# A change to a kernel

A Trainium2 kernel in Tile. Each change is traced through the code before it is run; then its result is given, and at the end why.

## The inputs

From the reference program:

~~~python
kernel_name = 'mk_perceiver_d1_seqx_r8_d5b9d4'
~~~

The reference program's inputs, by name, type and shape:

~~~text
x: float32 [16, 64, 256]
ctx_2048: float32 [16, 1601, 256]
L0_xattn_ln_w: float32 [256]
L0_xattn_ln_b: float32 [256]
L0_xattn_wq: float32 [2048, 256]
L0_xattn_wq_scale: float32 []
L0_xattn_q_in_scale: float32 [256]
L0_xattn_wqx: float32 [2048, 256]
L0_xattn_wqx_scale: float32 []
L0_xattn_qx_in_scale: float32 [256]
L0_xattn_wk: float32 [1024, 256]
L0_xattn_wk_scale: float32 []
L0_xattn_k_in_scale: float32 [256]
L0_xattn_wv: float32 [1024, 256]
L0_xattn_wv_scale: float32 []
L0_xattn_v_in_scale: float32 [256]
L0_xattn_w_kv_x: float32 [2048, 256]
L0_xattn_qln_w: float32 [128]
L0_xattn_qln_b: float32 [128]
L0_xattn_kln_w: float32 [128]
L0_xattn_kln_b: float32 [128]
L0_xattn_qxln_w: float32 [128]
L0_xattn_qxln_b: float32 [128]
L0_xattn_kxln_w: float32 [128]
L0_xattn_kxln_b: float32 [128]
L0_xattn_wproj: float32 [256, 4096]
L0_xattn_proj_w_scale: float32 []
L0_xattn_proj_in_scale: float32 []
L0_xattn_proj_smooth: float32 [4096]
L0_attn_attn_norm_w: float32 [256]
L0_attn_ffn_norm_w: float32 [256]
L0_attn_qkv_w: float32 [768, 256]
L0_attn_o_w: float32 [256, 256]
L0_attn_ffn_up_w: float32 [1024, 256]
L0_attn_ffn_down_w: float32 [256, 512]
L0_ffn_gate_w: float32 [704, 256]
L0_ffn_up_w: float32 [704, 256]
L0_ffn_down_w: float32 [256, 704]
L0_ffn_gate_s: float32 [704]
L0_ffn_up_s: float32 [704]
L0_ffn_down_s: float32 [256]
~~~

## The kernel

This version passes the check below.

~~~python
import heapq
import itertools
import math
from contextlib import ExitStack
import numpy as np
import concourse.bacc as bacc
import concourse.bass as bass
import concourse.tile as tile
from concourse import bass_isa, mybir
from concourse.bass_utils import run_bass_kernel_spmd
from concourse.masks import make_identity
F32 = mybir.dt.float32
F32R = mybir.dt.float32r
BF16 = mybir.dt.bfloat16
U16 = mybir.dt.uint16
AF = mybir.ActivationFunctionType
ALU = mybir.AluOpType
AX = mybir.AxisListType
PSUM = bass.MemoryType.PSUM
P = 128
B, S, H = 16, 64, 256
T = 1601
NH, G, D = 16, 8, 128
NT = B * S // P
NP = 4
NC = (T + P - 1) // P
TAIL = T - (NC - 1) * P
EPS = 1e-5
FP8_MAX = 448.0
INTER = 704
CHUNKS = [(0, 128), (128, 128), (256, 128), (384, 128), (512, 96), (608, 96)]
C_ATT = 1.0 / math.sqrt(D)
ROUND = 1.5 * 2.0**23
MASKED = -1e30
SCHEDULE = {
    0: (-9, [4, 11, 18, 25], [-1, 1, 14, 21]),
    1: (26, [36, 47, 58, 71], [40, 51, 62, 74]),
}
_COLS = {}
_N = 0
for _name, _w in [
    ("ln_w", 2), ("ln_b", 2), ("s_q", 2), ("s_k", 2), ("s_v", 2), ("s_qx", 2), ("smooth", 32),
    ("qln_w", 1), ("qln_b", 1), ("kln_w", 1), ("kln_b", 1), ("qxln_w", 1), ("qxln_b", 1), ("kxln_w", 1), ("kxln_b", 1),
    ("gate_s", 6), ("up_s", 6), ("wq_s", 1), ("wk_s", 1), ("wv_s", 1), ("wqx_s", 1), ("p_in", 1), ("p_w", 1),
]:
    _COLS[_name] = slice(_N, _N + _w)
    _N += _w
NCOL = _N
def body(tc, ctx, a):
    nc = tc.nc
    V, A, PE, GP = nc.vector, nc.scalar, nc.tensor, nc.gpsimd
    const = ctx.enter_context(tc.tile_pool(name="const", bufs=1))
    small = ctx.enter_context(tc.tile_pool(name="small", bufs=8))
    wp = ctx.enter_context(tc.tile_pool(name="wp", bufs=7))
    ctxp = ctx.enter_context(tc.tile_pool(name="ctxp", bufs=4))
    kp = ctx.enter_context(tc.tile_pool(name="kp", bufs=2))
    pp = ctx.enter_context(tc.tile_pool(name="pp", bufs=5))
    qp = ctx.enter_context(tc.tile_pool(name="qp", bufs=2))
    one = ctx.enter_context(tc.tile_pool(name="one", bufs=1))
    dram = ctx.enter_context(tc.tile_pool(name="dram", bufs=2, space=bass.MemoryType.DRAM))
    ps_mm = ctx.enter_context(tc.tile_pool(name="ps_mm", bufs=2, space=PSUM))
    ps_tr = ctx.enter_context(tc.tile_pool(name="ps_tr", bufs=2, space=PSUM))
    ps_s = ctx.enter_context(tc.tile_pool(name="ps_s", bufs=2, space=PSUM))
    ps_acc = ctx.enter_context(tc.tile_pool(name="ps_acc", bufs=1, space=PSUM))
    def tr_tile(name, dt=F32):
        return ps_tr.tile([P, 512], dt, tag="tr", name=name)
    def s_tile(name):
        return ps_s.tile([P, 512], F32, tag="s", name=name)
    heap, count = [], itertools.count()
    def spawn(step, rank, gen):
        heapq.heappush(heap, (step, rank, next(count), gen))
    def at(step, rank, fn):
        def once():
            fn()
            yield 1
        spawn(step, rank, once())
    def run():
        while heap:
            step, rank, _, gen = heapq.heappop(heap)
            wait = next(gen, None)
            if wait is not None:
                heapq.heappush(heap, (step + wait, rank, next(count), gen))
    xs_in = a["x"].rearrange("(i p) h -> i p h", p=P)
    xr = [const.tile([P, H], F32, tag=f"x{i}", name=f"x{i}") for i in range(NT)]
    nc.scalar.dma_start(out=xr[0], in_=xs_in[0])
    vec = const.tile([P, NCOL], F32, tag="vec", name="vec")
    nc.scalar.dma_start(out=vec, in_=a["vec"])
    w_kvT = a["w_kv_x"].rearrange("(k p) o -> p k o", p=P)
    wkx = const.tile([P, 2, 1024], F32, tag="wkx", name="wkx")
    def col(name, j=0):
        s = _COLS[name].start + j
        return vec[:, s : s + 1]
    ident = const.tile([P, P], F32, tag="ident", name="ident")
    make_identity(nc, ident)
    identb = const.tile([P, P], BF16, tag="identb", name="identb")
    V.tensor_copy(identb, ident)
    nhalf = const.tile([P, 8], F32, tag="nhalf", name="nhalf")
    GP.memset(nhalf, -0.5)
    rsc = const.tile([P, 40], F32, tag="rsc", name="rsc")
    s0 = _COLS["s_q"].start
    V.reciprocal(rsc, vec[:, s0 : s0 + 40])
    w0 = _COLS["wq_s"].start
    wsq = const.tile([P, 4], F32, tag="wsq", name="wsq")
    V.tensor_tensor(wsq, vec[:, w0 : w0 + 4], vec[:, w0 : w0 + 4], ALU.mult)
    pscale = const.tile([P, 1], F32, tag="pscale", name="pscale")
    V.tensor_tensor(pscale, col("p_in"), col("p_w"), ALU.mult)
    rows = const.tile([P, 3, H], F32, tag="rows", name="rows")
    shp = const.tile([P, 32 + 8 + P], F32, tag="shp", name="shp")
    rope, hmask, cmask = shp[:, 0:32], shp[:, 32:40], shp[:, 40 : 40 + P]
    tern = dram.tile([P, 3072], BF16, tag="tern", name="tern", bufs=1)
    wmean = const.tile([P, 3], F32, tag="wmean", name="wmean")
    def more_constants():
        for i in range(1, NT):
            nc.sync.dma_start(out=xr[i], in_=xs_in[i])
        nc.sync.dma_start(out=rows, in_=a["rows"].partition_broadcast(P))
        nc.sync.dma_start(out=shp, in_=a["shapes"])
    def rsqrt(out, in_, scale, g):
        n = in_.shape[0]
        ve = small.tile([P, 8], F32, tag="ve", name="ve")
        if scale is None:
            GP.tensor_scalar(ve[:n, :g], in_, EPS, None, ALU.add)
        else:
            GP.tensor_scalar(ve[:n, :g], in_, scale, EPS, ALU.mult, ALU.add)
        GP.tensor_tensor(out, ve[:n, :g], nhalf[:n, :g], ALU.pow)
    def norm_stats(src, g, w, scale=None, scale_sq=None):
        st = small.tile([P, 4, 6], F32, tag="st", name="st")
        mv = small.tile([P, 4, 2], F32, tag="mv", name="mv")
        rs = small.tile([P, 4], F32, tag="rs", name="rs")
        for j in range(g):
            V.bn_stats(st[:, j, :], src[:, j * w : (j + 1) * w])
            V.bn_aggr(mv[:, j, :], st[:, j, :])
        rsqrt(rs[:, :g], mv[:, :g, 1], None if scale is None else scale_sq, g)
        if scale is not None:
            GP.tensor_scalar(rs[:, :g], rs[:, :g], scale, None, ALU.mult)
        return mv, rs
    def norm_apply(out, src, stats, g, w):
        mv, rs = stats
        for j in range(g):
            V.tensor_scalar(
                out[:, j * w : (j + 1) * w], src[:, j * w : (j + 1) * w],
                mv[:, j, 0:1], rs[:, j : j + 1], ALU.subtract, ALU.mult,
            )
    def quant_tile():
        return qp.tile([P, 512], F32, tag="q_y", name="q_y")
    def fp8_round(y, emit):
        n = y.shape[1]
        yb = qp.tile([P, 512], BF16, tag="q_yb", name="q_yb")[:, :n]
        V.tensor_scalar(yb, y, FP8_MAX, -FP8_MAX, ALU.min, ALU.max)
        e = qp.tile([P, 512], U16, tag="q_e", name="q_e", bufs=1)[:, :n]
        V.tensor_single_scalar(e, yb.bitcast(U16), 0x7F80, ALU.bitwise_and)
        m = qp.tile([P, 512], BF16, tag="q_m", name="q_m", bufs=1)[:, :n]
        V.tensor_scalar(m, e.bitcast(BF16), 2.0**-6, 1.5 * 2.0**20, ALU.max, ALU.mult)
        V.tensor_tensor(y, yb, m, ALU.add)
        emit(y, m)
    def piece(name, *parts):
        t = wp.tile([P, 1024], F32, tag="w", name=name)
        for view, src in parts:
            nc.sync.dma_start(out=view(t), in_=src)
        return t
    def cols_of(name, o, n):
        return a[name].rearrange("(k p) o -> p k o", p=P)[:, :, o : o + n]
    def v2(t):
        return t.rearrange("p (k o) -> p k o", k=2)
    def raw_piece(kind, p):
        if kind in ("wq", "wqx"):
            return piece(kind, (v2, cols_of(kind, 512 * p, 512)))
        if kind == "wkv":
            return piece(
                kind, (lambda t: v2(t)[:, :, 0:256], cols_of("wk", 256 * p, 256)),
                (lambda t: v2(t)[:, :, 256:512], cols_of("wv", 256 * p, 256)),
            )
        return piece(
            "wproj",
            (lambda t: t.rearrange("p (f o) -> p f o", f=4),
             a["wproj"][512 * p : 512 * (p + 1), :].rearrange("(f p) o -> p f o", p=P)),
        )
    halves = {}
    def split(kind, p):
        raw = raw_piece(kind, p)
        yield 2
        cols = {"wq": [("s_q", 0, 512)], "wqx": [("s_qx", 0, 512)], "wkv": [("s_k", 0, 256), ("s_v", 256, 256)]}
        for name, o, n in cols.get(kind, []):
            for k in range(2):
                w = v2(raw)[:, k, o : o + n]
                V.tensor_scalar(w, w, col(name, k), None, ALU.mult)
        hi = wp.tile([P, 1024], F32R, tag="w", name="w_hi")
        A.copy(hi, raw)
        lo = wp.tile([P, 1024], F32R, tag="w", name="w_lo")
        V.tensor_tensor(lo, raw, hi.bitcast(F32), ALU.subtract)
        yield 1
        d = [dram.tile([P, 1024], F32, tag=f"{kind}{p}{e}", name=f"{kind}_{e}", bufs=1) for e in range(2)]
        for e, t in enumerate((hi, lo)):
            nc.sync.dma_start(out=d[e], in_=t.bitcast(F32))
        halves[kind, p] = d
    def weights(kind, p):
        out = []
        for d in halves[kind, p]:
            t = wp.tile([P, 1024], F32R, tag="w", name=kind)
            nc.sync.dma_start(out=t.bitcast(F32), in_=d)
            out.append(t)
        return out
    def to_cat(y, exact):
        cat = qp.tile([P, 4, P], F32R if exact else F32, tag="cat", name="cat")
        def emit(t, m):
            for g in range(2):
                V.tensor_tensor(
                    cat[:, 2 * g : 2 * g + 2, :].rearrange("p h (b s) -> p b h s", b=2),
                    t[:, 256 * g : 256 * (g + 1)].rearrange("p (b h s) -> p b h s", b=2, h=2),
                    m[:, 256 * g : 256 * (g + 1)].rearrange("p (b h s) -> p b h s", b=2, h=2), ALU.subtract,
                )
        fp8_round(y, emit)
        return cat
    def project_out(i, cat, ws):
        po = s_tile("po_p")
        for h in range(4):
            for e, w in enumerate(ws):
                PE.matmul(
                    po[:, 0:H], lhsT=cat[:, h, :], rhs=w[:, h * H : (h + 1) * H],
                    start=h + e == 0, stop=h == 3 and e == len(ws) - 1,
                )
        V.scalar_tensor_tensor(xr[i], po[:, 0:H], pscale, xr[i], ALU.mult, ALU.add)
    xqs, qxs = {}, {}
    def ln_tile(i):
        st = norm_stats(xr[i], 1, H)
        yield 1
        hid = one.tile([P, H], F32, tag="hid", name="hid")
        norm_apply(hid, xr[i], st, 1, H)
        st = norm_stats(hid, 1, H)
        yield 1
        norm_apply(hid, hid, st, 1, H)
        yield 1
        tr = tr_tile("tr_x")
        for k in range(2):
            PE.transpose(tr[:, k * P : (k + 1) * P], hid[:, k * P : (k + 1) * P], ident)
        lnT = one.tile([P, 2, P], F32, tag="hid", name="lnT")
        for k in range(2):
            V.tensor_scalar(lnT[:, k, :], tr[:, k * P : (k + 1) * P], col("ln_w", k), col("ln_b", k), ALU.mult, ALU.add)
        xqs[i] = [None] * 4
        for v, name in [(3, "s_qx"), (0, "s_q"), (1, "s_k"), (2, "s_v")]:
            yield 1
            y = quant_tile()[:, 0:256]
            for k in range(2):
                V.tensor_scalar(
                    y[:, k * P : (k + 1) * P], lnT[:, k, :], rsc[:, 2 * v + k : 2 * v + k + 1], None, ALU.mult
                )
            xv = one.tile([P, 2, P], F32R if i else F32, tag=f"xq{v}", name=f"xq{v}")
            def emit(t, m, xv=xv, name=name):
                V.tensor_tensor(xv.rearrange("p k t -> p (k t)"), t, m, ALU.subtract)
                for k in range(0 if i else 2):
                    V.tensor_scalar(xv[:, k, :], xv[:, k, :], col(name, k), None, ALU.mult)
            fp8_round(y, emit)
            xqs[i][v] = xv
    def project(out, xq, ws, o, n):
        for k in range(2):
            for e, w in enumerate(ws):
                PE.matmul(
                    out, lhsT=xq[:, k, :], rhs=v2(w)[:, k, o : o + n],
                    start=k + e == 0, stop=k == 1 and e == len(ws) - 1,
                )
    def heads(xq, ws, scale, scale_sq, lw, lb, out_t):
        ps = s_tile("ps_q")
        project(ps, xq, ws, 0, 512)
        qn = qp.tile([P, 512], F32, tag="qn", name="qn")
        A.copy(qn, ps)
        yield 1
        st = norm_stats(qn, 4, D, scale=scale, scale_sq=scale_sq)
        yield 1
        norm_apply(qn, qn, st, 4, D)
        yield 1
        tr = tr_tile("tr_q")
        for h in range(4):
            PE.transpose(tr[:, h * P : (h + 1) * P], qn[:, h * P : (h + 1) * P], ident)
        A.activation(
            out_t().rearrange("p b h s -> p h b s"), tr.rearrange("p (h b s) -> p h b s", h=4, b=2),
            AF.Identity, bias=lb, scale=lw,
        )
    def queries(i, p):
        ws = weights("wqx", p) if i else [raw_piece("wqx", p)]
        yield 3
        if p % 2 == 0:
            qxs[i, p // 2] = qp.tile([P, 2, 8, S], F32, tag="qx", name="qx")
        out = qxs[i, p // 2]
        yield from heads(
            xqs[i][3], ws, col("wqx_s"), wsq[:, 3:4], col("qxln_w"), col("qxln_b"),
            lambda: out[:, :, 4 * (p % 2) : 4 * (p % 2) + 4, :],
        )
    def self_attention(i, p):
        st = {}
        w_q = weights("wq", p) if i else [raw_piece("wq", p)]
        yield 1
        w_kv = weights("wkv", p) if i else [raw_piece("wkv", p)]
        yield 2
        xq = xqs[i]
        def q_tile():
            st["qT"] = one.tile([P, 2, 4, S], F32, tag="qT", name="qT")
            return st["qT"]
        q = heads(xq[0], w_q, col("wq_s"), wsq[:, 0:1], col("qln_w"), col("qln_b"), q_tile)
        next(q)
        yield 1
        ps = s_tile("ps_kv")
        for v in range(2):
            project(ps[:, 256 * v : 256 * (v + 1)], xq[1 + v], w_kv, 256 * v, 256)
        kn = one.tile([P, 256], F32, tag="kn1", name="kn1")
        A.copy(kn, ps[:, 0:256])
        vs = one.tile([P, 256], F32, tag="vs1", name="vs1")
        A.activation(vs, ps[:, 256:512], AF.Copy, scale=col("wv_s"))
        next(q)
        yield 1
        next(q)
        stats = norm_stats(kn, 2, D, scale=col("wk_s"), scale_sq=wsq[:, 1:2])
        yield 1
        next(q, None)
        norm_apply(kn, kn, stats, 2, D)
        yield 1
        tr = tr_tile("tr_k")
        for g in range(2):
            PE.transpose(tr[:, g * P : (g + 1) * P], kn[:, g * P : (g + 1) * P], ident)
        kT = one.tile([P, 2, P], F32, tag="kT1", name="kT1")
        A.activation(
            kT, tr[:, 0:256].rearrange("p (g t) -> p g t", g=2), AF.Identity, bias=col("kln_b"), scale=col("kln_w")
        )
        yield 1
        sc = s_tile("sc1")
        qT = st["qT"]
        for g in range(2):
            for b in range(2):
                j = 2 * g + b
                PE.matmul(
                    sc[:, j * S : (j + 1) * S], lhsT=qT[:, b, 2 * g : 2 * g + 2, :].rearrange("p h s -> p (h s)"),
                    rhs=kT[:, g, b * S : (b + 1) * S], start=True, stop=True,
                )
        mx = small.tile([P, 4], F32, tag="mx", name="mx")
        V.reduce_max(mx, sc[:, 0:256].rearrange("p (j t) -> p j t", j=4), axis=AX.X)
        nb = small.tile([P, 4], F32, tag="nb", name="nb")
        V.tensor_scalar(nb, mx, -C_ATT, None, ALU.mult)
        pr = one.tile([P, 4, S], F32, tag="pr1", name="pr1")
        sm = small.tile([P, 4], F32, tag="sm", name="sm")
        for j in range(4):
            A.activation(
                pr[:, j, :], sc[:, j * S : (j + 1) * S], AF.Exp, bias=nb[:, j : j + 1], scale=C_ATT,
                accum_out=sm[:, j : j + 1],
            )
        yield 1
        rv = small.tile([P, 4], F32, tag="rv", name="rv")
        V.reciprocal(rv, sm)
        V.tensor_tensor(pr, pr, rv.unsqueeze(2).to_broadcast([P, 4, S]), ALU.mult)
        yield 1
        tr = tr_tile("tr_p")
        for g in range(2):
            PE.transpose(tr[:, g * P : (g + 1) * P], pr[:, 2 * g : 2 * g + 2, :].rearrange("p j t -> p (j t)"), ident)
        pT = one.tile([P, 2, P], F32, tag="pT1", name="pT1")
        V.tensor_copy(pT, tr[:, 0:256].rearrange("p (g q) -> p g q", g=2))
        w_p = weights("wproj", p) if i else [raw_piece("wproj", p)]
        yield 1
        y = quant_tile()
        y5 = y.rearrange("p (g b h s) -> p b g h s", g=2, b=2, h=2)
        po = [s_tile(f"po_s{b}") for b in range(2)]
        for g in range(2):
            for b in range(2):
                PE.matmul(
                    po[b][:, g * P : (g + 1) * P], lhsT=vs[b * S : (b + 1) * S, g * D : (g + 1) * D],
                    rhs=pT[b * S : (b + 1) * S, g, :], start=True, stop=True,
                )
        r4 = rsc[:, 8 + 4 * p : 12 + 4 * p].rearrange("p (g h) -> p g h", g=2)
        for b in range(2):
            V.tensor_tensor(
                y5[:, b], po[b][:, 0:256].rearrange("p (g h s) -> p g h s", g=2, h=2),
                r4.unsqueeze(3).to_broadcast([P, 2, 2, S]), ALU.mult,
            )
        cat = to_cat(y, i > 0)
        yield 2
        project_out(i, cat, w_p)
    def rows_of(c):
        return P if c < NC - 1 else TAIL
    pairs = {}
    def unit(i, hh, bb, base):
        b = 2 * i + bb
        st = {"cxT": {}, "cxN": {}, "ps": {}, "ss": {}, "rs": {}, "kn": {}, "kT": {}, "P": {}, "pT": {}}
        pair = pairs.setdefault((i, hh), {})
        def load_T(c):
            t0 = c * P
            n = min(256, T - t0)
            t = ctxp.tile([P, 2, 256], F32, tag="ctxT", name="ctxT")
            nc.sync.dma_start(out=t[:, :, :n], in_=a["ctx"][b].rearrange("(k p) t -> p k t", p=P)[:, :, t0 : t0 + n])
            st["cxT"][c // 2] = t
        def load_N(c):
            n = rows_of(c)
            t = ctxp.tile([P, H], F32, tag="ctxN", name="ctxN")
            nc.sync.dma_start(out=t[:n, :], in_=a["ctx_n"][b][c * P : c * P + n, :])
            st["cxN"][c] = t
        def project(c):
            n, o = rows_of(c), (c % 2) * P
            ps = ps_mm.tile([P, 512], F32, tag="mm", name="ps_k")
            for k in range(2):
                PE.matmul(
                    ps[:n, :], lhsT=st["cxT"][c // 2][:, k, o : o + n], rhs=wkx[:, k, 512 * hh : 512 * (hh + 1)],
                    start=k == 0, stop=k == 1,
                )
            sq = one.tile([P, 512], F32, tag="sq", name="sq")
            A.activation(sq[:n], ps[:n], AF.Square)
            st["ps"][c], st["ss"][c] = ps, sq
        def squares(c):
            n = rows_of(c)
            ss = small.tile([P, 4], F32, tag="ss", name="ss")
            V.reduce_sum(ss[:n], st["ss"].pop(c)[:n].rearrange("p (g d) -> p g d", g=4), axis=AX.X)
            rs = small.tile([P, 4], F32, tag="rsx", name="rsx")
            rsqrt(rs[:n], ss[:n], 1.0 / D, 4)
            st["rs"][c] = rs
        def normalise(c):
            n, ps, rs = rows_of(c), st["ps"].pop(c), st["rs"].pop(c)
            kn = one.tile([P, 512], F32, tag="kn", name="kn", bufs=2)
            V.tensor_tensor(
                kn[:n].rearrange("p (g d) -> p g d", g=4), ps[:n].rearrange("p (g d) -> p g d", g=4),
                rs[:n].unsqueeze(2).to_broadcast([n, 4, D]), ALU.mult,
            )
            st["kn"][c] = kn
        def transpose_k(c):
            n, j = rows_of(c), c // 4
            kn = st["kn"].pop(c)
            if j not in st["kT"]:
                if j < 3:
                    st["kT"][j] = kp.tile([P, 4, 512], F32, tag="kT", name="kT")
                else:
                    st["kT"][j] = kp.tile([P, 4, TAIL], F32, tag="kTt", name="kTt")
            tr = tr_tile("tr_kx")
            for g in range(4):
                PE.transpose(tr[:, g * P : g * P + n], kn[:n, g * D : (g + 1) * D], ident[:n, :n])
            o = (c % 4) * P
            A.activation(
                st["kT"][j][:, :, o : o + n], tr.rearrange("p (g t) -> p g t", g=4)[:, :, 0:n],
                AF.Identity, bias=col("kxln_b"), scale=col("kxln_w"),
            )
        def score(j, g):
            w = 512 if j < 3 else TAIL
            if j not in st["P"]:
                if j < 3:
                    st["P"][j] = pp.tile([P, 4, 512], F32, tag="P", name="P")
                else:
                    st["P"][j] = pp.tile([P, 4, TAIL], F32, tag="Pt", name="Pt", bufs=2)
            if "mx" not in st:
                st["mx"] = small.tile([P, 4, 4], F32, tag="mxx", name="mxx")
                st["sm"] = small.tile([P, 4, 4], F32, tag="smx", name="smx")
            ps = s_tile("s")
            PE.matmul(
                ps[:, :w], lhsT=qxs[i, hh][:, bb, 2 * g : 2 * g + 2, :].rearrange("p h s -> p (h s)"),
                rhs=st["kT"][j][:, g, :w], start=True, stop=True,
            )
            V.tensor_scalar(
                st["P"][j][:, g, :], ps[:, :w], C_ATT, None, ALU.mult, ALU.max, accum_out=st["mx"][:, g, j : j + 1]
            )
        def maximum():
            st["nb"] = small.tile([P, 4], F32, tag="nbx", name="nbx")
            V.tensor_reduce(st["nb"], st["mx"], AX.X, ALU.max, negate=True)
        def exponent(j, g):
            pj = st["P"][j][:, g, :]
            A.activation(pj, pj, AF.Exp, bias=st["nb"][:, g : g + 1], accum_out=st["sm"][:, g, j : j + 1])
        def sums():
            rv = small.tile([P, 4], F32, tag="rvx", name="rvx")
            V.reduce_sum(rv, st["sm"], axis=AX.X)
            V.reciprocal(rv, rv)
            d = dram.tile([4, P], F32, tag="rvd", name="rvd")
            nc.sync.dma_start(out=d.rearrange("g q -> q g"), in_=rv)
            st["rvd"] = d
        def sums_in():
            d = st["rvd"]
            if bb == 0:
                pair["rvb"] = one.tile([P, 4, 2, P], F32, tag="rvb", name="rvb")
            nc.sync.dma_start(out=pair["rvb"][:, :, bb, :], in_=d.partition_broadcast(P))
        def transpose_p(c):
            n, j, o = rows_of(c), c // 4, (c % 4) * P
            tr = tr_tile("tr_px")
            for g in range(4):
                PE.transpose(tr[:n, g * P : (g + 1) * P], st["P"][j][:, g, o : o + n], ident)
            pT = one.tile([P, 512], F32, tag="pT", name="pT", bufs=2)
            if c % 2:
                V.tensor_copy(pT[:n], tr[:n])
            else:
                A.copy(pT[:n], tr[:n])
            st["pT"][c] = pT
        def accumulate(c):
            n = rows_of(c)
            if c == 0:
                st["acc"] = [ps_acc.tile([P, 512], F32, tag=f"acc{k}", name=f"acc{k}") for k in range(2)]
            pT, cx = st["pT"].pop(c), st["cxN"].pop(c)
            for k in range(2):
                PE.matmul(st["acc"][k], lhsT=cx[:n, k * P : (k + 1) * P], rhs=pT[:n], start=c == 0, stop=c == NC - 1)
            if c == NC - 1:
                if bb == 0:
                    pair["pc"] = one.tile([P, 2, 4, 2, P], F32, tag="pc", name="pc")
                A.copy(pair["pc"][:, 0, :, bb, :], st["acc"][0].rearrange("p (g q) -> p g q", g=4))
                V.tensor_copy(pair["pc"][:, 1, :, bb, :], st["acc"][1].rearrange("p (g q) -> p g q", g=4))
        for c in range(NC):
            if c % 2 == 0:
                at(base + c - 5, 0, lambda c=c: load_T(c))
            at(base + c, 2, lambda c=c: project(c))
            at(base + c, 8, lambda c=c: squares(c))
            at(base + c + 1, 1, lambda c=c: normalise(c))
            at(base + c + 2, 3, lambda c=c: transpose_k(c))
            at(base + c + 18, 0, lambda c=c: load_N(c))
            at(base + c + 20, 4, lambda c=c: transpose_p(c))
            at(base + c + 21, 5, lambda c=c: accumulate(c))
        for g in range(4):
            for j in range(3):
                at(base + 4 * j + 6 + g, 6, lambda j=j, g=g: score(j, g))
            at(base + 16 + g // 2, 7, lambda g=g: score(3, g))
            at(base + 18 + g // 2, 4.5, lambda g=g: exponent(0, g))
            at(base + 20 + g, 4.5, lambda g=g: exponent(1, g))
            at(base + 24 + g, 4.5, lambda g=g: exponent(2, g))
            at(base + 28 + g // 2, 4.5, lambda g=g: exponent(3, g))
        at(base + 18, 1, maximum)
        at(base + 31, 7, sums)
        at(base + 33, 7, sums_in)
    def pair_out(i, hh):
        pair = pairs[i, hh]
        wv = piece("wvx", (v2, w_kvT[:, :, 1024 + 512 * hh : 1536 + 512 * hh]))
        yield 1
        w_p = [weights("wproj", 4 + 2 * hh)]
        yield 1
        w_p.append(weights("wproj", 5 + 2 * hh))
        yield 1
        cats = []
        for gp in range(2):
            po = s_tile("po_x")
            for g2 in range(2):
                g = 2 * gp + g2
                for k in range(2):
                    PE.matmul(
                        po[:, g2 * 256 : (g2 + 1) * 256], lhsT=v2(wv)[:, k, g * D : (g + 1) * D],
                        rhs=pair["pc"][:, k, g].rearrange("p b q -> p (b q)"), start=k == 0, stop=k == 1,
                    )
            y = quant_tile()
            V.tensor_tensor(y, po, pair["rvb"][:, 2 * gp : 2 * gp + 2].rearrange("p g b q -> p (g b q)"), ALU.mult)
            for g2 in range(2):
                h0 = 24 + 8 * hh + 4 * gp + 2 * g2
                yg = y[:, g2 * 256 : (g2 + 1) * 256].rearrange("p (b h s) -> p b h s", b=2, h=2)
                V.tensor_tensor(yg, yg, rsc[:, h0 : h0 + 2].unsqueeze(1).unsqueeze(3).to_broadcast([P, 2, 2, S]), ALU.mult)
            cats.append(to_cat(y, True))
            yield 1
        project_out(i, cats[0], w_p[0])
        yield 1
        project_out(i, cats[1], w_p[1])
    def ternary():
        dn = a["ffn_down_w"].rearrange("(k p) o -> p k o", p=P)
        q0, o0 = cols_of("qkv_w", 0, 768), cols_of("o_w", 0, H)
        jobs = [
            (3 * H * H, [(0, q0[:, 0, :], None), (768, q0[:, 1, :], None)]),
            (H * H, [(1536, o0, 2)]),
            (512 * H, [(2048, dn, 4)]),
        ]
        for j, (n, parts) in enumerate(jobs):
            ws_ = []
            for _, src, k in parts:
                w = {0: 768, 1: 512, 2: 1024}[j]
                def view(t, w=w, k=k):
                    return t[:, :w] if k is None else t[:, :w].rearrange("p (k o) -> p k o", k=k)
                ws_.append(piece("wt", (view, src))[:, :w])
            yield 2
            asum = small.tile([P, 2], F32, tag="asum", name="asum")
            for e, w in enumerate(ws_):
                V.tensor_reduce(asum[:, e : e + 1], w, AX.X, ALU.add, apply_absolute_value=True)
            if len(ws_) == 2:
                V.tensor_tensor(asum[:, 0:1], asum[:, 0:1], asum[:, 1:2], ALU.add)
            tot = small.tile([P, 1], F32, tag="tot", name="tot")
            GP.partition_all_reduce(tot, asum[:, 0:1], P, bass_isa.ReduceOp.add)
            yield 1
            V.tensor_scalar(wmean[:, j : j + 1], tot, 1.0 / n, 1e-5, ALU.mult, ALU.max)
            ws = small.tile([P, 1], F32, tag="ws", name="ws")
            V.reciprocal(ws, wmean[:, j : j + 1])
            for (o, _, _), w in zip(parts, ws_):
                V.tensor_scalar(w, w, ws, 1.0, ALU.mult, ALU.min)
                V.tensor_scalar(w, w, -1.0, ROUND, ALU.max, ALU.add)
                q = wp.tile([P, 2048], BF16, tag="w", name="tq")[:, : w.shape[1]]
                V.tensor_scalar(q, w, ROUND, None, ALU.subtract)
                yield 1
                nc.sync.dma_start(out=tern[:, o : o + w.shape[1]], in_=q)
    def ternary_piece(o, n):
        t = wp.tile([P, 2048], BF16, tag="w", name="tern_w")[:, :n]
        nc.sync.dma_start(out=t, in_=tern[:, o : o + n])
        return t
    def b1(name, dt=F32):
        return one.tile([P, 256 if dt == F32 else 512], dt, tag="b1", name=name, bufs=4)
    def b2(name):
        return one.tile([P, 512], F32, tag="b2", name=name, bufs=3)
    def b2b(name):
        return one.tile([P, 512], F32, tag="b2b", name=name, bufs=2)
    def rmsnorm(src, wrow, name):
        sq = b1("sq3")
        ss = small.tile([P, 1], F32, tag="ss3", name="ss3")
        A.activation(sq, src, AF.Square, accum_out=ss)
        rs = small.tile([P, 1], F32, tag="rs1", name="rs1")
        rsqrt(rs, ss, 1.0 / H, 1)
        yield 1
        h = b1(name)
        V.scalar_tensor_tensor(h, src, rs, wrow, ALU.mult, ALU.mult)
        return h
    def act_quant(src, w, j):
        am = small.tile([P, 1], F32, tag="am", name="am")
        V.tensor_reduce(am, src, AX.X, ALU.max, apply_absolute_value=True)
        V.tensor_scalar(am, am, 1e-5, None, ALU.max)
        sc = small.tile([P, 1], F32, tag="asc", name="asc")
        V.reciprocal(sc, am)
        V.tensor_scalar(sc, sc, 127.0, None, ALU.mult)
        f = small.tile([P, 1], F32, tag="fsc", name="fsc")
        V.tensor_scalar(f, am, wmean[:, j : j + 1], 1.0 / 127.0, ALU.mult, ALU.mult)
        u = b2("aq_u")
        V.tensor_scalar(u[:, :w], src, sc, 127.0, ALU.mult, ALU.min)
        V.tensor_scalar(u[:, :w], u[:, :w], -128.0, ROUND, ALU.max, ALU.add)
        q = b1("aq_q", BF16)
        V.tensor_scalar(q[:, :w], u[:, :w], ROUND, None, ALU.subtract)
        yield 1
        tr = tr_tile("tr_aq", BF16)
        for k in range(w // P):
            PE.transpose(tr[:, k * P : (k + 1) * P], q[:, k * P : (k + 1) * P], identb)
        qT = b1("aq_t", BF16)
        V.tensor_copy(qT[:, :w], tr[:, :w])
        yield 1
        return qT.rearrange("p (k t) -> p k t", k=4), f
    outs = a["out"].rearrange("(i p) h -> i p h", p=P)
    def last_parts(i, start):
        st = norm_stats(xr[i], 1, H)
        yield 1
        xa = one.tile([P, H], F32, tag="xa", name="xa")
        norm_apply(xa, xr[i], st, 1, H)
        h = yield from rmsnorm(xa, rows[:, 0, :], "h")
        tqkv = ternary_piece(0, 1536).rearrange("p (k o) -> p k o", k=2)
        hT, f = yield from act_quant(h, H, 0)
        ps = s_tile("ps_qk3")
        for k in range(2):
            PE.matmul(ps, lhsT=hT[:, k, :], rhs=tqkv[:, k, 0:512], start=k == 0, stop=k == 1)
        qk = b2("qk")
        A.activation(qk, ps, AF.Copy, scale=f)
        ps = s_tile("ps_v3")
        for k in range(2):
            PE.matmul(ps[:, 0:256], lhsT=hT[:, k, :], rhs=tqkv[:, k, 512:768], start=k == 0, stop=k == 1)
        vx = one.tile([P, 16, 17], F32, tag="vx", name="vx")
        GP.memset(vx[:, :, 16:17], 1.0)
        A.activation(vx[:, :, 0:16], ps[:, 0:256].rearrange("p (h d) -> p h d", h=16), AF.Copy, scale=f)
        yield 1
        q4 = qk.rearrange("p (h e d) -> p h e d", h=32, e=2)
        r1, r2 = b2("r1"), b2("r2")
        GP.tensor_tensor(
            r1.rearrange("p (h d) -> p h d", h=32), qk.rearrange("p (h d) -> p h d", h=32),
            rope[:, 0:16].unsqueeze(1).to_broadcast([P, 32, 16]), ALU.mult,
        )
        r24 = r2.rearrange("p (h e d) -> p h e d", h=32, e=2)
        for e in range(2):
            V.tensor_tensor(
                r24[:, :, e, :], q4[:, :, 1 - e, :],
                rope[:, 16 + 8 * e : 24 + 8 * e].unsqueeze(1).to_broadcast([P, 32, 8]), ALU.mult,
            )
        yield 1
        V.tensor_tensor(r1, r1, r2, ALU.add)
        yield 1
        tr = tr_tile("tr_qk")
        for j in range(4):
            PE.transpose(tr[:, j * P : (j + 1) * P], r1[:, j * P : (j + 1) * P], ident)
        qkT = one.tile([P, 768], F32, tag="t3", name="qkT")[:, 0:512]
        A.copy(qkT, tr)
        yield 1
        cx = one.tile([P, H], F32, tag="cx3", name="cx3")
        def quarter(j, c):
            qm = b2b("qm").rearrange("p (h t) -> p h t", h=4)
            V.tensor_tensor(
                qm, qkT[:, j * P : (j + 1) * P].unsqueeze(1).to_broadcast([P, 4, P]),
                hmask[:, 4 * c : 4 * c + 4].unsqueeze(2).to_broadcast([P, 4, P]), ALU.mult,
            )
            yield 1
            sc = s_tile("sc3")
            for h in range(4):
                PE.matmul(
                    sc[:, h * P : (h + 1) * P], lhsT=qm[:, h, :], rhs=qkT[:, 256 + j * P : 256 + (j + 1) * P],
                    start=True, stop=True,
                )
            sm = b2("sm3").rearrange("p (h t) -> p h t", h=4)
            V.tensor_tensor(
                sm, sc.rearrange("p (h t) -> p h t", h=4), cmask.unsqueeze(1).to_broadcast([P, 4, P]), ALU.add
            )
            mx = small.tile([P, 4], F32, tag="mx3", name="mx3")
            V.reduce_max(mx, sm, axis=AX.X)
            V.tensor_tensor(sm, sm, mx.unsqueeze(2).to_broadcast([P, 4, P]), ALU.subtract)
            yield 1
            A.activation(sm, sm, AF.Exp, scale=0.25)
            yield 1
            tr = tr_tile("tr_p3")
            for h in range(4):
                PE.transpose(tr[:, h * P : (h + 1) * P], sm[:, h, :], ident)
            pT = b2b("pT3")
            A.copy(pT, tr)
            yield 1
            av = s_tile("av")
            for h in range(4):
                PE.matmul(
                    av[:, h * 17 : (h + 1) * 17], lhsT=pT[:, h * P : (h + 1) * P], rhs=vx[:, 8 * j + 4 * c + h, :],
                    start=True, stop=True,
                )
            av3 = av[:, 0 : 4 * 17].rearrange("p (h d) -> p h d", h=4)
            rv = small.tile([P, 4], F32, tag="rv3", name="rv3")
            V.reciprocal(rv, av3[:, :, 16])
            o = 128 * j + 64 * c
            V.tensor_tensor(
                cx[:, o : o + 64].rearrange("p (h d) -> p h d", h=4), av3[:, :, 0:16],
                rv.unsqueeze(2).to_broadcast([P, 4, 16]), ALU.mult,
            )
        s0 = start + 9
        for n in range(4):
            spawn(s0 + 3 * n, 5.6, quarter(n // 2, n % 2))
        yield 3 * 3 + 5
        to = ternary_piece(1536, 512).rearrange("p (k o) -> p k o", k=2)
        yield 1
        cT, f = yield from act_quant(cx, H, 1)
        po = s_tile("po_o")
        for k in range(2):
            PE.matmul(po[:, 0:H], lhsT=cT[:, k, :], rhs=to[:, k, :], start=k == 0, stop=k == 1)
        V.scalar_tensor_tensor(xa, po[:, 0:H], f, xa, ALU.mult, ALU.add)
        w_up = [piece("wup", (lambda t: t, cols_of("ffn_up_w", 0, 1024)[:, k, :])) for k in range(2)]
        yield 1
        hn = yield from rmsnorm(xa, rows[:, 1, :], "hn")
        yield 1
        tr = tr_tile("tr_hn")
        for k in range(2):
            PE.transpose(tr[:, k * P : (k + 1) * P], hn[:, k * P : (k + 1) * P], ident)
        hnT = b1("hnT").rearrange("p (k t) -> p k t", k=2)
        V.tensor_copy(hnT.rearrange("p k t -> p (k t)"), tr[:, 0:256])
        yield 1
        pg, pu = s_tile("ps_g3"), s_tile("ps_u3")
        for o, ps in ((0, pg), (512, pu)):
            for k in range(2):
                PE.matmul(ps, lhsT=hnT[:, k, :], rhs=w_up[k][:, o : o + 512], start=k == 0, stop=k == 1)
        sg = b2("sg")
        A.activation(sg, pg, AF.Silu)
        V.tensor_tensor(sg, sg, pu, ALU.mult)
        yield 1
        tdn = ternary_piece(2048, 1024).rearrange("p (k o) -> p k o", k=4)
        sT, f = yield from act_quant(sg, 512, 2)
        po = s_tile("po_d")
        for k in range(4):
            PE.matmul(po[:, 0:H], lhsT=sT[:, k, :], rhs=tdn[:, k, :], start=k == 0, stop=k == 3)
        V.scalar_tensor_tensor(xa, po[:, 0:H], f, xa, ALU.mult, ALU.add)
        V.tensor_tensor(xr[i], xr[i], xa, ALU.add)
        st = norm_stats(xr[i], 1, H)
        yield 1
        w_gu = [
            piece("w_ff", (lambda t: v2(t[:, 0:768]), cols_of(name, 0, 384))) for name in ("gate_w", "up_w")
        ]
        xn = b1("xn3")
        norm_apply(xn, xr[i], st, 1, H)
        yield 1
        tr = tr_tile("tr_xn")
        for k in range(2):
            PE.transpose(tr[:, k * P : (k + 1) * P], xn[:, k * P : (k + 1) * P], ident)
        xT = b1("xT3").rearrange("p (k t) -> p k t", k=2)
        V.tensor_copy(xT.rearrange("p k t -> p (k t)"), tr[:, 0:256])
        yield 1
        hd = one.tile([P, 768], F32, tag="t3", name="hd3").rearrange("p (c t) -> p c t", c=6)
        for c, (c0, n) in enumerate(CHUNKS):
            if c == 3:
                w_gu = [
                    piece("w_ff", (lambda t: v2(t[:, 0:640]), cols_of(name, 384, 320))) for name in ("gate_w", "up_w")
                ]
                yield 2
            c1 = c0 if c < 3 else c0 - 384
            pgu = s_tile("pgu")
            for e in range(2):
                w = v2(w_gu[e][:, 0 : 768 if c < 3 else 640])
                for k in range(2):
                    PE.matmul(
                        pgu[:n, e * P : (e + 1) * P], lhsT=w[:, k, c1 : c1 + n], rhs=xT[:, k, :],
                        start=k == 0, stop=k == 1,
                    )
            sgc = one.tile([P, P], F32, tag="sgc", name="sgc", bufs=2)
            A.activation(sgc[:n], pgu[:n, 0:P], AF.Silu, scale=col("gate_s", c)[:n])
            V.scalar_tensor_tensor(hd[:n, c, :], pgu[:n, P : 2 * P], col("up_s", c)[:n], sgc[:n], ALU.mult, ALU.mult)
            yield 1
        w_dn = [
            piece("w_dn", (lambda t: t.rearrange("p (c o) -> p c o", c=4),
                           a["down_w"][0:512, :].rearrange("(c p) o -> p c o", p=P))),
            piece("w_dn", (lambda t: t[0:96, 0:512].rearrange("p (c o) -> p c o", c=2),
                           a["down_w"][512:704, :].rearrange("(c p) o -> p c o", p=96))),
        ]
        yield 2
        po = s_tile("po_f")
        for c, (c0, n) in enumerate(CHUNKS):
            w = w_dn[c // 4]
            PE.matmul(
                po[:, 0:H], lhsT=hd[:n, c, :], rhs=w[:n, (c % 4) * H : (c % 4 + 1) * H],
                start=c == 0, stop=c == len(CHUNKS) - 1,
            )
        ot = b1("ot3")
        V.tensor_tensor(ot, po[:, 0:H], rows[:, 2, :], ALU.mult)
        V.tensor_tensor(ot, ot, xr[i], ALU.add)
        nc.sync.dma_start(out=outs[i], in_=ot)
    def centre(hh):
        for k in range(2):
            w3 = wkx[:, k, 512 * hh : 512 * (hh + 1)].rearrange("p (g d) -> p g d", g=4)
            wm = small.tile([P, 4], F32, tag="wm", name="wm")
            V.reduce_sum(wm, w3, axis=AX.X)
            V.tensor_scalar(wm, wm, 1.0 / D, None, ALU.mult)
            V.tensor_tensor(w3, w3, wm.unsqueeze(2).to_broadcast([P, 4, D]), ALU.subtract)
    def load_wkx(hh):
        nc.sync.dma_start(out=wkx[:, :, 512 * hh : 512 * (hh + 1)], in_=w_kvT[:, :, 512 * hh : 512 * (hh + 1)])
    load_wkx(0)
    at(-6, 2, lambda: centre(0))
    at(6, 0, lambda: load_wkx(1))
    at(9, 9, lambda: centre(1))
    at(-1, 0, more_constants)
    EX = 5.5
    for i in range(NT):
        base = 52 * i
        for hh in range(2):
            for bb in range(2):
                unit(i, hh, bb, base + 26 * hh + 13 * bb)
            spawn(base + 26 * hh + 13 + 38 - 3, 5.2, pair_out(i, hh))
        ln0, sa0, qx0 = SCHEDULE[i] if i in SCHEDULE else (base - 33, [base - 20 + 13 * p for p in range(4)], [base - 16 + 13 * p for p in range(4)])
        spawn(ln0, EX, ln_tile(i))
        for p in range(4):
            spawn(sa0[p] - 3, EX, self_attention(i, p))
            spawn(qx0[p] - 3, EX, queries(i, p))
        spawn(base + 83, 5.6, last_parts(i, base + 83))
    spawn(60, 5.7, ternary())
    order = [(kind, p) for p in range(4) for kind in ("wq", "wkv", "wqx", "wproj")]
    order[4:4], order[14:14] = [("wproj", 4), ("wproj", 5)], [("wproj", 6), ("wproj", 7)]
    for n, (kind, p) in enumerate(order):
        spawn(10 + 11 * n // 5, 5.8, split(kind, p))
    run()
def _shapes():
    inv = (1.0 / np.float32(10000.0) ** (np.arange(0, 16, 2, dtype=np.float32) / np.float32(16))).astype(np.float32)
    fr = np.outer(np.arange(S, dtype=np.float32), inv).astype(np.float32)
    cos, sin = np.cos(fr).astype(np.float32), np.sin(fr).astype(np.float32)
    out = np.zeros((P, 32 + 8 + P), np.float32)
    out[:, 0:32] = np.tile(np.concatenate([cos, cos, -sin, sin], axis=1), (2, 1))
    r = np.arange(P)
    out[:, 32:40] = r[:, None] // 16 == np.arange(8)[None, :]
    seen = (r[:, None] // 8 == r[None, :] // 8) & (r[None, :] <= r[:, None])
    out[:, 40:] = np.where(seen, 0.0, MASKED)
    return out
def kernel(**inputs):
    n = {k: np.asarray(v) for k, v in inputs.items()}
    X, ATT, FF = "L0_xattn_", "L0_attn_", "L0_ffn_"
    def t(a):
        return np.ascontiguousarray(np.swapaxes(a, -1, -2))
    vec = np.zeros((P, NCOL), np.float32)
    def put(name, arr):
        vec[:, _COLS[name]] = arr
    for name in ("ln_w", "ln_b"):
        put(name, n[X + name].reshape(2, P).T)
    for name in ("q", "k", "v", "qx"):
        put("s_" + name, n[f"{X}{name}_in_scale"].reshape(2, P).T)
        put(f"w{name}_s", n[f"{X}w{name}_scale"].reshape(1, 1))
    put("smooth", n[X + "proj_smooth"].reshape(32, P).T)
    for name in ("qln", "kln", "qxln", "kxln"):
        for e in ("_w", "_b"):
            put(name + e, n[X + name + e].reshape(P, 1))
    for name in ("gate_s", "up_s"):
        for c, (c0, w) in enumerate(CHUNKS):
            vec[:w, _COLS[name].start + c] = n[FF + name][c0 : c0 + w]
    put("p_in", n[X + "proj_in_scale"].reshape(1, 1))
    put("p_w", n[X + "proj_w_scale"].reshape(1, 1))
    arrays = {
        "x": np.ascontiguousarray(n["x"].reshape(B * S, H)),
        "ctx": t(n["ctx_2048"]),
        "ctx_n": n["ctx_2048"],
        "vec": vec,
        "rows": np.stack([n[ATT + "attn_norm_w"], n[ATT + "ffn_norm_w"], n[FF + "down_s"]]),
        "shapes": _shapes(),
        "wq": t(n[X + "wq"]),
        "wqx": t(n[X + "wqx"]),
        "wk": t(n[X + "wk"]),
        "wv": t(n[X + "wv"]),
        "w_kv_x": t(n[X + "w_kv_x"]),
        "wproj": t(n[X + "wproj"]),
        "qkv_w": t(n[ATT + "qkv_w"]),
        "o_w": t(n[ATT + "o_w"]),
        "ffn_up_w": t(n[ATT + "ffn_up_w"]),
        "ffn_down_w": t(n[ATT + "ffn_down_w"]),
        "gate_w": t(n[FF + "gate_w"]),
        "up_w": t(n[FF + "up_w"]),
        "down_w": t(n[FF + "down_w"]),
    }
    nc = bacc.Bacc("TRN2", target_bir_lowering=False, num_devices=1)
    aps = {k: nc.dram_tensor(f"in_{k}", v.shape, F32, kind="ExternalInput").ap() for k, v in arrays.items()}
    aps["out"] = nc.dram_tensor("out_0", (B * S, H), F32, kind="ExternalOutput").ap()
    with tile.TileContext(nc) as tc, ExitStack() as ctx:
        body(tc, ctx, aps)
    r = run_bass_kernel_spmd(nc, [{f"in_{k}": v for k, v in arrays.items()}], core_ids=[0])
    return r.results[0]["out_0"].reshape(B, S, H)
~~~

## The check

Each version is built for the chip and then run in the instruction-level simulator with its race detector on. The run must end, and the outputs must be finite and agree with the reference within bounds. A version can fail by a data race, a semaphore race, a deadlock, NaN or inf, wrong values, a read of memory that it has not written, or a refusal by the build. The simulator fills memory that was never written with NaN and refuses most reads of bytes that still belong to an earlier tile. Tile gives a tile its slot at its first write; tiles of one tag take their slots in the order in which the code first writes them, while other ready work may be reordered; a deadlock over slots is found when the kernel is built.

## Change 1, to the kernel above

~~~diff
--- before.py
+++ after.py
@@ -53,8 +53,8 @@
     small = ctx.enter_context(tc.tile_pool(name="small", bufs=8))
     wp = ctx.enter_context(tc.tile_pool(name="wp", bufs=7))
     ctxp = ctx.enter_context(tc.tile_pool(name="ctxp", bufs=4))
-    kp = ctx.enter_context(tc.tile_pool(name="kp", bufs=2))
-    pp = ctx.enter_context(tc.tile_pool(name="pp", bufs=5))
+    kp = ctx.enter_context(tc.tile_pool(name="kp", bufs=3))
+    pp = ctx.enter_context(tc.tile_pool(name="pp", bufs=20))
     qp = ctx.enter_context(tc.tile_pool(name="qp", bufs=2))
     one = ctx.enter_context(tc.tile_pool(name="one", bufs=1))
     dram = ctx.enter_context(tc.tile_pool(name="dram", bufs=2, space=bass.MemoryType.DRAM))
@@ -372,7 +372,12 @@
         project_out(i, cat, w_p)
     def rows_of(c):
         return P if c < NC - 1 else TAIL
-    pairs = {}
+    pairs, mark = {}, {}
+    def behind(ins, other):
+        tc.add_manual_dep(
+            ins.ins, other.ins.name,
+            mybir.DependencyInfo(mybir.DependencyClass.NoSync, mybir.DependencyReason.DATA), reason="order",
+        )
     def unit(i, hh, bb, base):
         b = 2 * i + bb
         st = {"cxT": {}, "cxN": {}, "ps": {}, "ss": {}, "rs": {}, "kn": {}, "kT": {}, "P": {}, "pT": {}}
@@ -409,79 +414,79 @@
         def normalise(c):
             n, ps, rs = rows_of(c), st["ps"].pop(c), st["rs"].pop(c)
             kn = one.tile([P, 512], F32, tag="kn", name="kn", bufs=2)
-            V.tensor_tensor(
+            mark["kn"] = V.tensor_tensor(
                 kn[:n].rearrange("p (g d) -> p g d", g=4), ps[:n].rearrange("p (g d) -> p g d", g=4),
                 rs[:n].unsqueeze(2).to_broadcast([n, 4, D]), ALU.mult,
             )
             st["kn"][c] = kn
         def transpose_k(c):
-            n, j = rows_of(c), c // 4
-            kn = st["kn"].pop(c)
-            if j not in st["kT"]:
-                if j < 3:
-                    st["kT"][j] = kp.tile([P, 4, 512], F32, tag="kT", name="kT")
-                else:
-                    st["kT"][j] = kp.tile([P, 4, TAIL], F32, tag="kTt", name="kTt")
+            n, kn = rows_of(c), st["kn"].pop(c)
             tr = tr_tile("tr_kx")
             for g in range(4):
                 PE.transpose(tr[:, g * P : g * P + n], kn[:n, g * D : (g + 1) * D], ident[:n, :n])
-            o = (c % 4) * P
+            kT = kp.tile([P, 4, P], F32, tag="kT", name="kT")
             A.activation(
-                st["kT"][j][:, :, o : o + n], tr.rearrange("p (g t) -> p g t", g=4)[:, :, 0:n],
+                kT[:, :, 0:n], tr.rearrange("p (g t) -> p g t", g=4)[:, :, 0:n],
                 AF.Identity, bias=col("kxln_b"), scale=col("kxln_w"),
             )
-        def score(j, g):
-            w = 512 if j < 3 else TAIL
-            if j not in st["P"]:
-                if j < 3:
-                    st["P"][j] = pp.tile([P, 4, 512], F32, tag="P", name="P")
-                else:
-                    st["P"][j] = pp.tile([P, 4, TAIL], F32, tag="Pt", name="Pt", bufs=2)
-            if "mx" not in st:
-                st["mx"] = small.tile([P, 4, 4], F32, tag="mxx", name="mxx")
-                st["sm"] = small.tile([P, 4, 4], F32, tag="smx", name="smx")
+            st["kT"][c] = kT
+        def score(c):
+            n, kT = rows_of(c), st["kT"].pop(c)
             ps = s_tile("s")
-            PE.matmul(
-                ps[:, :w], lhsT=qxs[i, hh][:, bb, 2 * g : 2 * g + 2, :].rearrange("p h s -> p (h s)"),
-                rhs=st["kT"][j][:, g, :w], start=True, stop=True,
-            )
-            V.tensor_scalar(
-                st["P"][j][:, g, :], ps[:, :w], C_ATT, None, ALU.mult, ALU.max, accum_out=st["mx"][:, g, j : j + 1]
-            )
+            for g in range(4):
+                PE.matmul(
+                    ps[:n, g * P : (g + 1) * P], lhsT=kT[:, g, 0:n],
+                    rhs=qxs[i, hh][:, bb, 2 * g : 2 * g + 2, :].rearrange("p h s -> p (h s)"), start=True, stop=True,
+                )
+            pc = pp.tile([P, 512], F32, tag="P", name="P")
+            A.activation(pc[:n], ps[:n], AF.Copy, scale=C_ATT)
+            if c == 0:
+                st["M"] = one.tile([P, 512], F32, tag="M", name="M")
+                V.tensor_copy(st["M"], ps)
+            else:
+                V.tensor_tensor(st["M"][:n], ps[:n], st["M"][:n], ALU.max)
+            st["P"][c] = pc
+        def turned(what, op):
+            tr = tr_tile("tr_m")
+            for g in range(4):
+                PE.transpose(tr[:, g * P : (g + 1) * P], st[what][:, g * P : (g + 1) * P], ident)
+            r = small.tile([P, 4], F32, tag="red", name="red")
+            V.tensor_reduce(r, tr.rearrange("p (g t) -> p g t", g=4), AX.X, op)
+            return r
+        def out_rows(r):
+            d = dram.tile([4, P], F32, tag="rowd", name="rowd", bufs=4)
+            nc.sync.dma_start(out=d.rearrange("g q -> q g"), in_=r)
+            return d
         def maximum():
-            st["nb"] = small.tile([P, 4], F32, tag="nbx", name="nbx")
-            V.tensor_reduce(st["nb"], st["mx"], AX.X, ALU.max, negate=True)
-        def exponent(j, g):
-            pj = st["P"][j][:, g, :]
-            A.activation(pj, pj, AF.Exp, bias=st["nb"][:, g : g + 1], accum_out=st["sm"][:, g, j : j + 1])
+            r = turned("M", ALU.max)
+            V.tensor_scalar(r, r, C_ATT, None, ALU.mult)
+            st["mxd"] = out_rows(r)
+        def maximum_in():
+            st["mx"] = one.tile([P, 4, P], F32, tag="mx", name="mx")
+            nc.sync.dma_start(out=st["mx"], in_=st["mxd"].partition_broadcast(P))
+        def exponent(c):
+            n, pc = rows_of(c), st["P"][c]
+            ins = V.tensor_tensor(pc[:n], pc[:n], st["mx"][:n].rearrange("p g q -> p (g q)"), ALU.subtract)
+            behind(ins, mark["kn"])
+            A.activation(pc[:n], pc[:n], AF.Exp)
+            if c == 1:
+                st["S"] = one.tile([P, 512], F32, tag="S", name="S")
+                GP.tensor_tensor(st["S"], st["P"][0], pc, ALU.add)
+            elif c > 1:
+                GP.tensor_tensor(st["S"][:n], st["S"][:n], pc[:n], ALU.add)
         def sums():
-            rv = small.tile([P, 4], F32, tag="rvx", name="rvx")
-            V.reduce_sum(rv, st["sm"], axis=AX.X)
-            V.reciprocal(rv, rv)
-            d = dram.tile([4, P], F32, tag="rvd", name="rvd")
-            nc.sync.dma_start(out=d.rearrange("g q -> q g"), in_=rv)
-            st["rvd"] = d
+            r = turned("S", ALU.add)
+            V.reciprocal(r, r)
+            st["rvd"] = out_rows(r)
         def sums_in():
-            d = st["rvd"]
             if bb == 0:
                 pair["rvb"] = one.tile([P, 4, 2, P], F32, tag="rvb", name="rvb")
-            nc.sync.dma_start(out=pair["rvb"][:, :, bb, :], in_=d.partition_broadcast(P))
-        def transpose_p(c):
-            n, j, o = rows_of(c), c // 4, (c % 4) * P
-            tr = tr_tile("tr_px")
-            for g in range(4):
-                PE.transpose(tr[:n, g * P : (g + 1) * P], st["P"][j][:, g, o : o + n], ident)
-            pT = one.tile([P, 512], F32, tag="pT", name="pT", bufs=2)
-            if c % 2:
-                V.tensor_copy(pT[:n], tr[:n])
-            else:
-                A.copy(pT[:n], tr[:n])
-            st["pT"][c] = pT
+            nc.sync.dma_start(out=pair["rvb"][:, :, bb, :], in_=st["rvd"].partition_broadcast(P))
         def accumulate(c):
             n = rows_of(c)
             if c == 0:
                 st["acc"] = [ps_acc.tile([P, 512], F32, tag=f"acc{k}", name=f"acc{k}") for k in range(2)]
-            pT, cx = st["pT"].pop(c), st["cxN"].pop(c)
+            pT, cx = st["P"].pop(c), st["cxN"].pop(c)
             for k in range(2):
                 PE.matmul(st["acc"][k], lhsT=cx[:n, k * P : (k + 1) * P], rhs=pT[:n], start=c == 0, stop=c == NC - 1)
             if c == NC - 1:
@@ -496,20 +501,14 @@
             at(base + c, 8, lambda c=c: squares(c))
             at(base + c + 1, 1, lambda c=c: normalise(c))
             at(base + c + 2, 3, lambda c=c: transpose_k(c))
+            at(base + c + 3, 6, lambda c=c: score(c))
             at(base + c + 18, 0, lambda c=c: load_N(c))
-            at(base + c + 20, 4, lambda c=c: transpose_p(c))
+            at(base + c + 20, 1.5, lambda c=c: exponent(c))
             at(base + c + 21, 5, lambda c=c: accumulate(c))
-        for g in range(4):
-            for j in range(3):
-                at(base + 4 * j + 6 + g, 6, lambda j=j, g=g: score(j, g))
-            at(base + 16 + g // 2, 7, lambda g=g: score(3, g))
-            at(base + 18 + g // 2, 4.5, lambda g=g: exponent(0, g))
-            at(base + 20 + g, 4.5, lambda g=g: exponent(1, g))
-            at(base + 24 + g, 4.5, lambda g=g: exponent(2, g))
-            at(base + 28 + g // 2, 4.5, lambda g=g: exponent(3, g))
-        at(base + 18, 1, maximum)
-        at(base + 31, 7, sums)
-        at(base + 33, 7, sums_in)
+        at(base + 16, 4, maximum)
+        at(base + 18, 0.5, maximum_in)
+        at(base + 34, 4, sums)
+        at(base + 36, 0.5, sums_in)
     def pair_out(i, hh):
         pair = pairs[i, hh]
         wv = piece("wvx", (v2, w_kvT[:, :, 1024 + 512 * hh : 1536 + 512 * hh]))
@@ -809,13 +808,13 @@
         for hh in range(2):
             for bb in range(2):
                 unit(i, hh, bb, base + 26 * hh + 13 * bb)
-            spawn(base + 26 * hh + 13 + 38 - 3, 5.2, pair_out(i, hh))
+            spawn(base + 26 * hh + 13 + 41 - 3, 5.2, pair_out(i, hh))
         ln0, sa0, qx0 = SCHEDULE[i] if i in SCHEDULE else (base - 33, [base - 20 + 13 * p for p in range(4)], [base - 16 + 13 * p for p in range(4)])
         spawn(ln0, EX, ln_tile(i))
         for p in range(4):
             spawn(sa0[p] - 3, EX, self_attention(i, p))
             spawn(qx0[p] - 3, EX, queries(i, p))
-        spawn(base + 83, 5.6, last_parts(i, base + 83))
+        spawn(base + 86, 5.6, last_parts(i, base + 86))
     spawn(60, 5.7, ternary())
     order = [(kind, p) for p in range(4) for kind in ("wq", "wkv", "wqx", "wproj")]
     order[4:4], order[14:14] = [("wproj", 4), ("wproj", 5)], [("wproj", 6), ("wproj", 7)]
~~~

### Trace

1. The hunks in order.
- Pools: `kp` 2→3, `pp` 5→20.
- `mark` and `behind`: a NoSync edge between two Vector instructions.
- `normalise` records `mark["kn"]`.
- `transpose_k` makes one `kT` `[P,4,P]` tile per chunk.
- `score(c)` now handles all four `g` for one chunk, with keys on partitions. It writes a `P` tile per chunk and a running `M`.
- `turned`, `out_rows`, `maximum` and `maximum_in` are new, with tags `tr`, `red`, `rowd` and `mx` (in `one`).
- `exponent(c)` subtracts `mx`, takes Exp, and sums into `S` on GpSimd.
- `sums` and `sums_in` are rewritten, and `transpose_p` goes away.
- `accumulate` takes `st["P"]` directly.
- Schedule: score at `base+c+3` rank 6, exponent at `base+c+20` rank 1.5, and new steps for the maximum and the sums. `pair_out` and `last_parts` move 3 later.

2. Space. `P` was 5×8 KiB and is now 20×2 KiB, so it stays equal, and `Pt` goes. `kT` drops from 16 KiB to 6 KiB. In `one`, `pT` (4 KiB) goes, while `M`, `S` and `mx` add 6 KiB. The net is a decrease. PSUM tags are unchanged.

3. Slots of `P`. Chunk c is written at `base+c+3` rank 6 and last read at `base+c+21` rank 5. Units are 13 steps apart with 13 chunks, so one tile is made per step and about 18 live at once. 20 slots hold them. `kT`: made at `base+c+2`, read at `base+c+3`, three slots. Both close.

4. Operands. `V.tensor_tensor(st["M"][:n], ps[:n], st["M"][:n], ALU.max)` has one PSUM input, within the limit the Trainium skill states in "PSUM — Partial Sum Buffer". The GpSimd adds read and write SBUF only. The score matmul has K=128, output rows `n` and columns `g*128` within one 2 KiB bank. Each is a single `start=True, stop=True` matmul, so clearing the bank's bits for the next `g` harms no data already written.

5. Layout and tails. `ps[key, g, (h s)]` is the old pT layout, so `accumulate` gets keys on partitions. For c=12, n=65: `M` and `S` are updated on `[:n]` only, and were fully written by c=0 and c=1. `pc[:n]` alone is read by `accumulate`. This closes.

6. `mx`, one slot. Unit u's `exponent(12)` is at `base+32` rank 1.5, but unit u+1's `maximum_in` is at `base+31` rank 0.5. Does that make a cycle? The DMA must wait for `exponent(11)` and `exponent(12)` of unit u. Those need `P` tiles written by `base+15`, the old `mx`, and the mark: at `base+32` that is `normalise(5)` of unit u+2. That normalise needs `kn`, `kT` and `P` slots freed by `accumulate(u,6)` or earlier, and none of them needs the new `mx`. Other ready work may pass the held DMA, so no cycle appears.

7. `S`, one slot. Unit u+1 writes it first at `base+34` rank 1.5, and unit u's `sums` reads the old one at `base+34` rank 4. `sums` needs a `tr` slot behind `transpose_k(u+2,6)`, which waits on `kT` slots freed by `score(u+2,3)` and not on the new `S`. Held, but no cycle. `M`: `maximum` at `base+16` rank 4 precedes the next unit's `score(0)` at `base+16` rank 6.

8. The manual edge. `exponent` goes behind the latest `mark["kn"]`, an earlier Vector instruction. The mark exists because `normalise(0)` at step 1 precedes `exponent(0)` at step 20. The edge points backwards in code, and step 6, which counts the mark, found no cycle.

9. The moved read of `qxs`. Before, `score(0, g)` ran at `base+6+g` and read only heads `2g` and `2g+1`. Now `score(0)` runs at `base+3` rank 6 and reads `qxs[i, hh][:, bb, 2 * g : 2 * g + 2, :]` for g=0..3, that is heads 0..7. Who has written heads 0..7 by step 3 of unit 0?

`queries(0,p)` writes `out[:, :, 4 * (p % 2) : 4 * (p % 2) + 4, :]`, so p=0 covers heads 0..3 and p=1 covers heads 4..7. `SCHEDULE[0]` gives `qx0 = [-1, 1, 14, 21]`, spawned at `qx0[p] - 3`.

For p=0: starts at -4, `yield 3` to -1. `heads` then projects, and after three `yield 1` the transposes and `A.activation(out_t()...)` come at step 2.

For p=1: starts at -2, resumes at 1, project at 1, statistics at 2, apply at 3, and the activation that writes heads 4..7 at step 4 rank 5.5.

`score(0)` of unit (0, hh=0, bb=0) is at 0+0+3 = step 3 rank 6. The heap pops every step 3 item before any step 4 item. So in code order the g=2 and g=3 matmuls read heads 4..7 before any instruction writes them.

10. Does anything order the write first? Tile derives a read-after-write edge from accesses already traced, and for heads 4..7 none exists yet. The later activation is instead a write-after-read, ordered behind the matmul. The tile has its slot through p=0's write at step 2, and it is the first tile of the `qx` tag, so those bytes were never written. The old code met g=2 at step 8, after step 4. The finding stands on every schedule.

11. Other places with the same read.
- Chunk 1 of unit 0: step 4 rank 6, after the step 4 rank 5.5 write.
- i=0, hh=1: p=3 writes at 24, read at 29.
- i=1, hh=0: p=1 writes at 51+3=54, read at 55; hh=1: 77 against 81.
- i≥2, hh=0: `base-16+13+3 = base`, read at `base+3`; hh=1: `base+26` against `base+29`.

Only the very first score is early.

12. Later moves. `pair_out` reads `pc` and `rvb` at pair base +54 and +55. `rvb` for bb=1 is filled at +49, and the next pair's `pc` and `rvb` come at +59 and +62. This closes.

13. Weighing. The one-slot `mx` and `S` overlaps are held without a cycle, leaving a small chance of a deadlock. The read of heads 4..7 at step 3 is certain and comes at the first score. The matmul would consume bytes no instruction has written, and the NaN fill would follow into `M` and `P` were the read let through. The forecast is a failure by a read of never-written memory, with NaN as the next nearest label.

Verdict before the run: it reads memory that it has not written, or goes out of bounds (chance of passing: 4 in 100).

### Result

The version read memory that it had not written, or went out of bounds.

~~~text
RuntimeError: Attempt to read data for sbuf tensor qx_233 (id: 62) accessed memory that's uninitialized
~~~

## Trying a fix

Steps 9 and 10 found it: `qx_233` is the first `qx` tile, its heads 4..7 read at step 3 rank 6, written at step 4 rank 5.5. A repair must put that write first; starting `queries(0, 1)` one step earlier keeps the new score order.

~~~diff
--- before.py
+++ after.py
@@ -34,5 +34,5 @@
 MASKED = -1e30
 SCHEDULE = {
-    0: (-9, [4, 11, 18, 25], [-1, 1, 14, 21]),
+    0: (-9, [4, 11, 18, 25], [-1, 0, 14, 21]),
     1: (26, [36, 47, 58, 71], [40, 51, 62, 74]),
 }
~~~

`queries(0, 1)` now loads at -3, projects at 0 and writes heads 4..7 at step 3 rank 5.5, before `score(0)` at rank 6. Its input `xqs[0][3]` exists since step -5, and the two `qn` slots still hold: the first is released at step 2, before the next use at step 4. The remaining risk is a fault hidden so far, chiefly the one-slot `mx` and `S` overlaps, for which no cycle was found. Chance of passing: 86 in 100.

The patched version passed the check.

The run confirms that the heads 4..7 of the first `qx` tile are now written before `score(0)` reads them; the patched version was not run on a chip. The patch cures the fault: the read becomes a true dependency on the write. It keeps every part of the change and gives up only one step of delay before `queries(0, 1)`. The printed code shows no second place to mend.

## Why change 1 failed

The deciding rule, that a tile must be written before it is read, comes from the check. Tile can only order a write traced later behind the read. Before the change the late slices protected these lines: the kernel read g=2 at `base + 4 * j + 6 + g`, step 8, and g=3 at step 9. A chip would be harmed too: by the code's order, the matmul takes whatever SBUF holds, so those heads' scores against chunk 0 in the first unit are wrong (not run).

The trace in hindsight. The forecast was right. Step 9 decided it and holds, with step 10 showing that no dependency could put the later activation first. The comparisons in step 11 hold as well.

One detail of step 1 is false: `maximum` is not new, since the kernel before the change already had `def maximum():` and the diff rewrites its body and moves its call. Nothing later in the trace rests on that.

The first result settles that these bytes were unwritten when read, and shows that the build finished, so the single-slot overlaps of `mx` and `S` in steps 6 and 7 gave no deadlock there. The patched version keeps both tags at one slot and ran to its end with a pass, which bears out the conclusion of those two steps for its schedule.

To carry over. When a change makes a consumer read in one step what it formerly read slice by slice over several steps, compute the step and rank at which each slice's producer writes and compare the last one with the new read, first trip included.
